# A change to a kernel

A Trainium2 kernel in raw Bass. Each change is traced through the code before it is run; then its result is given, and at the end why.

## The inputs

The reference program's inputs, by name, type and shape:

~~~text
x: float32 [16, 512, 128]
adj: float32 [16, 512, 512]
nodemask: float32 [16, 512]
L0_gnn_weight: float32 [256, 128]
L0_gnn_bias: float32 [128]
L0_ffn_router_w: float32 [32, 128]
L0_ffn_router_b: float32 [32]
L0_ffn_W1: float32 [32, 128, 32]
L0_ffn_b1: float32 [32, 32]
L0_ffn_W2: float32 [32, 32, 128]
L0_ffn_b2: float32 [32, 128]
L1_gnn_W: float32 [128, 128]
L1_gnn_b: float32 [128]
L1_gnn_a1: float32 [128]
L1_gnn_a2: float32 [128]
L1_gnn_att_b: float32 []
L1_ffn_gamma: float32 [128]
L1_ffn_beta: float32 [128]
L1_ffn_Wr: float32 [128, 8]
L1_ffn_br: float32 [8]
L1_ffn_W1: float32 [8, 128, 256]
L1_ffn_b1: float32 [8, 256]
L1_ffn_W2: float32 [8, 256, 128]
L1_ffn_b2: float32 [8, 128]
~~~

## The kernel

This version passes the check below. Parts that the changes do not touch are left out, as marked.

~~~python
from collections import namedtuple
from contextlib import ExitStack
import numpy as np
import concourse.bass as bass
from concourse import mybir
ALU = mybir.AluOpType
ACT = mybir.ActivationFunctionType
F32 = mybir.dt.float32
F32R = mybir.dt.float32r
BF16 = mybir.dt.bfloat16
AX_X = mybir.AxisListType.X
P = 128
G = 16
NT = 4
N = NT * P
D = 128
E0, H0 = 32, 32
E1, H1 = 8, 256
C0N = E0 * H0 // P
C1N = E1 * H1 // P
# ... lines 21 to 23 left out
CW = 256
# ... lines 25 to 35 left out
def graph(n):
    return Graph(n // 2, n % 2)
def number(g):
    return g.pair * 2 + g.par
def before(g):
    return Graph(g.pair, 0) if g.par else Graph(g.pair - 1, 1)
class Signal:
    def __init__(self, sem, each=1):
        self.sem, self.each = sem, each
# ... lines 45 to 53 stand in the diff
            return ctx.enter_context(nc.sbuf_tensor(name, shape, dt))
        def ps(name, shape, dt=F32):
            return ctx.enter_context(nc.psum_tensor(name, shape, dt))
        def sig(name, each=1):
            return Signal(ctx.enter_context(nc.semaphore(name)), each)
        def sigs(name, n):
            return [sig(f"{name}{i}") for i in range(n)]
        small = sb("small", [P, SMALL])
        cbf = sb("cbf", [P, P + C0N * P + E1 * P], BF16)
        ident_b = cbf[:, 0:P]
        off_w = [cbf[:, P + c * P:P + (c + 1) * P] for c in range(C0N)]
        pick_w = [cbf[:, P + (C0N + e) * P:P + (C0N + e + 1) * P] for e in range(E1)]
# ... lines 66 to 72 stand in the diff
        rw0 = [sb(f"rw0_{s}", [P, E0], F32R) for s in "hl"]
# ... lines 74 to 86 stand in the diff
        mask2 = sb("mask2", [P, G * NT])
        mcur = sb("mcur", [P, NT])
# ... lines 89 to 103 stand in the diff
        xg_h = sb("xg_h", [P, 2, N], F32R)
# ... lines 105 to 111 stand in the diff
        sc0 = sb("sc0", [P, NT, E0])
        m0 = sb("m0", [P, 2, NT])
# ... lines 114 to 119 stand in the diff
        sgm = sb("sgm", [P, NT, N])
        att = sb("att", [P, NT, N])
        den = sb("den", [P, 4, NT])
        lg1 = sb("lg1", [P, NT, E1])
        r1 = sb("r1", [P, 12, NT, E1])
# ... lines 125 to 133 stand in the diff
        two = ps("two", [P, NT, CW])
        tr = ps("tr", [P, N])
        acc0 = ps("acc0", [P, N])
        tr_b = tr[:, 0:N // 2].bitcast(BF16)
        small_in, cbf_in, w0up_in, w1up_in, w0dn_in, w1dn_in = (sig(n) for n in (
            "small_in", "cbf_in", "w0up_in", "w1up_in", "w0dn_in", "w1dn_in"))
        x_in, adj_in, res_out = sigs("x_in", 2), sigs("adj_in", 2), sigs("res_out", 2)
        set0_ok, set1_ok, set2_ok, set_pool, v_ps, c_ps = sig("set0_ok"), sig("set1_ok"), sig("set2_ok"), sig("set_pool"), sig("v_ps"), sig("c_ps")
# ... lines 142 to 144 left out
        xt_hi, xt_lo = sigs("xt_hi", 4), sigs("xt_lo", 4)
# ... lines 146 to 148 left out
        lg0_ps, pick0, sel0_ps, sel0_ok = sig("lg0_ps"), sig("pick0", 7), sig("sel0_ps"), sig("sel0_ok")
        up0_ps, h0_ok, dn0_ps, yo0_ok, yot0_ps, x2_ok = (
            sig("up0_ps", C0N), sig("h0_ok", C0N), sig("dn0_ps", C0N), sig("yo0_ok"), sig("yot0_ps"), sig("x2_ok"))
        s1_ps, h_ps, s2_ok, hsb_ok = sig("s1_ps"), sig("h_ps"), sig("s2_ok"), sig("hsb_ok")
        sgm_ok, att_ok, agg1_ps, den_ok, x3_ok = (
            sig("sgm_ok", NT), sig("att_ok", NT), sig("agg1_ps"), sig("den_ok", 4), sig("x3_ok"))
        lg1_ps, pick1, pow1, w3_ps, w3_ok = (
            sig("lg1_ps"), sig("pick1", 21), sig("pow1"), sig("w3_ps"), sig("w3_ok"))
        wb_ps, up1_ps, gel_ok, hm_ok, dn1_ps, yo1_ok, yot1_ps, res_ok = (
# ... lines 158 to 163 stand in the diff
            def at(f):
                stage(*[graph(n) if 0 <= n < G else None for n in range(f, f + 5)])
            for f in range(-4, 3):
                at(f)
            with eng.Fori(1, 1 + (G - 8) // 2) as i:
# ... lines 169 to 173 left out
        def _(eng):
            def wait(s, g, k=None):
                eng.wait_ge(s.sem, s.after(g, k))
            def load_x(g):
                eng.dma_start(xa[:, g.par], x_d[bass.ds(number(g), 1)].rearrange("g p t d -> p (g t) d")
                              ).then_inc(x_in[g.par].sem, 16)
            def load_adj(g, j):
                eng.dma_start(adj[:, g.par, j], adj_d[bass.ds(number(g), 1), :, j].rearrange("g p n -> p (g n)")
                              ).then_inc(adj_in[g.par].sem, 16)
            def store(g):
                wait(res_ok, g)
                eng.dma_start(out_d[bass.ds(number(g), 1)].rearrange("g p t d -> p (g t) d"), res[:, g.par]
                              ).then_inc(res_out[g.par].sem, 16)
            load_x(graph(0))
            eng.dma_start(small[:, :], small_d).then_inc(small_in.sem, 16)
            for j in range(NT):
# ... lines 190 to 202 stand in the diff
                        wait(att_ok, b, j + 1)
                        load_adj(a, j)
                if a and number_after(a, 2) is not None:
                    wait(x1_ok, a)
                    load_x(number_after(a, 2))
                if f and not (isinstance(f.pair, int) and number(f) == 0):
# ... lines 209 to 215 left out
            for par in range(2):
                eng.wait_ge(res_out[par].sem, 16 * (G // 2))
        @block.gpsimd
        def _(eng):
            def wait(s, g, k=None):
                eng.wait_ge(s.sem, s.after(g, k))
# ... lines 222 to 224 left out
            eng.memset(hsb[:, :, D:D + 1], 1.0).then_inc(set_pool.sem, 1)
            eng.wait_ge(set_pool.sem, SET_POOL)
# ... lines 227 to 245 stand in the diff
            def wait(s, g, k=None):
                eng.wait_ge(s.sem, s.after(g, k))
            def three(out, lhs, rhs, start, stop):
                mm(out, lhs[0], rhs[0], start=start, stop=False)
                mm(out, lhs[0], rhs[1], start=False, stop=False)
                return mm(out, lhs[1], rhs[0], start=False, stop=stop)
            eng.wait_ge(small_in.sem, 16)
            mm(two[:, 0, 0:D + 2], col("w1n"), col("a1a2"), start=True, stop=True).then_inc(v_ps.sem, 1)
            mm(two[:, 2, 0:2], col("brep"), col("a1a2", D - 1, D + 1), start=True, stop=True).then_inc(c_ps.sem, 1)
# ... lines 255 to 257 left out
            def first(g):
                return isinstance(g.pair, int) and number(g) == 0
            def turn(l, g, t_free):
                wait(xn_ok[l], g)
                for s, h in t_free:
                    wait(s, h)
                for t in range(NT):
                    last = nc.tensor.transpose(tr[:, t * P:(t + 1) * P], xn[l][:, t, :], col("ident"))
                last.then_inc(xt_ps[l].sem, 1)
            def project0(g, two_free):
                wait(xt_hi[0], g)
                wait(xt_lo[0], g)
                for s, h in two_free:
                    wait(s, h)
                for t in range(NT):
                    x = [xt_h[0][:, t * P:(t + 1) * P], xt_l[0][:, t * P:(t + 1) * P]]
                    last = three(two[:, t, 0:2 * D], x, [wg0[0][:, :], wg0[1][:, :]], True, True)
                last.then_inc(y_ps.sem, 1)
            def gather(g, weights, values, done):
                for t in range(NT):
                    for k in range(NT):
                        last = mm(two[:, t, 0:D + 1], weights[:, k, t * P:(t + 1) * P], values[:, k, :],
                                  start=(k == 0), stop=(k == NT - 1))
                last.then_inc(done.sem, 1)
            def route(g, x, w, n, done):
                for t in range(NT):
                    xs = [x[0][:, t * P:(t + 1) * P], x[1][:, t * P:(t + 1) * P]]
                    last = three(tr[:, t * n:(t + 1) * n], xs, [w[0][:, :], w[1][:, :]], True, True)
                last.then_inc(done.sem, 1)
            def turn_b(src, done):
                for t in range(NT):
                    last = nc.tensor.transpose(tr_b[:, t * P:(t + 1) * P], src[:, t, :], ident_b)
                last.then_inc(done.sem, 1)
            def back(g, src, done):
                for t in range(NT):
# ... lines 293 to 315 stand in the diff
            def unit(n, f, k):
                kind, u = UNITS[n]
                if kind == "K":
                    if k:
                        if u == 0:
                            wait(sel0_ok, k)
                        up_free(n, f, k)
# ... lines 323 to 330 stand in the diff
                    if u == 0:
                        wait(xt_hi[3], f)
                        wait(xt_lo[3], f)
                    up_free(n, f, k)
                    w = [w1up[0][:, u * P:(u + 1) * P], w1up[1][:, u * P:(u + 1) * P]]
                    three(up[n % 2][:, :], w, [xg_h[:, f.par, :], xg_l[:, f.par, :]], True, True
                          ).then_inc(up1_ps.sem, 1)
                    if u % 2 == 1:
                        if u == 1:
                            wait(w3_ok, f)
                            if prev:
                                wait(hm_ok, prev)
                        else:
# ... lines 344 to 393 stand in the diff
                    wait(s2_ok, b)
                    if a:
                        wait(z_ok, a)
                    wait(att_ok, b)
                    gather(b, att, hsb, agg1_ps)
# ... lines 399 to 401 left out
                if a:
                    wait(z_ok, a)
                    if b:
                        wait(x3_ok, b)
# ... lines 406 to 441 stand in the diff
                        wait(w3_ok, b)
# ... lines 443 to 460 stand in the diff
        def _(eng):
            act = nc.scalar.activation
            def wait(s, g, k=None):
                eng.wait_ge(s.sem, s.after(g, k))
            eng.wait_ge(small_in.sem, 16)
            def first(g):
                return isinstance(g.pair, int) and number(g) == 0
            def hi(l, g):
                wait(xt_ps[l], g)
                act(xt_h[l][:, :], tr[:, :], ACT.Copy).then_inc(xt_hi[l].sem, 1)
            def unit(n, f, k):
                kind, u = UNITS[n]
# ... lines 473 to 536 stand in the diff
            v = nc.vector
            def wait(s, g, k=None):
                eng.wait_ge(s.sem, s.after(g, k))
            def first(g):
                return isinstance(g.pair, int) and number(g) == 0
            step_n = [0]
            def step(ins):
                step_n[0] += 1
                ins.then_inc(set_step.sem, 1)
                eng.wait_ge(set_step.sem, step_n[0])
            def split(pair, src):
                step(v.tensor_copy(pair[0], src))
                step(v.tensor_tensor(pair[1], src, pair[0].bitcast(F32), ALU.subtract))
# ... lines 550 to 564 stand in the diff
            split([wg0[0][:, :], wg0[1][:, :]], col("wg0"))
            split([rw0[0][:, :], rw0[1][:, :]], col("rw0"))
            eng.wait_ge(v_ps.sem, 1)
            eng.wait_ge(c_ps.sem, 1)
            split([wv1[0][:, :], wv1[1][:, :]], two[:, 0, 0:D])
            split([wg1[0][:, D:D + 1], wg1[1][:, D:D + 1]], two[:, 0, D:D + 1])
            step(v.tensor_scalar(score_c[:, :], two[:, 2, 0:1], col("attb"), None, ALU.add))
            v.tensor_tensor(score_c[:, :], two[:, 2, 1:2], score_c[:, :], ALU.add).then_inc(set0_ok.sem, 1)
            def set_up_1():
                v.memset(w3[:, :, :], 0.0)
                v.memset(wg1[0][:, D + 1:D + 2].bitcast(F32), 0.0)
                v.memset(wg1[1][:, D + 1:D + 2].bitcast(F32), 0.0)
                bias_parts(0, "b20", b20[:, :])
# ... lines 578 to 592 stand in the diff
                    last = v.bn_stats(st[:, l, t], x[:, t, :])
                last.then_inc(stats[l].sem, 1)
                wait(stats[l], g)
                even, odd = st[:, l, :, 0:3], st[:, l, :, 3:6]
                v.tensor_tensor(mv[:, l, :, 0:2], even[:, :, 1:3], odd[:, :, 1:3], ALU.add)
                v.tensor_tensor(mv[:, l, :, 2], even[:, :, 1], odd[:, :, 1], ALU.subtract
                                ).then_inc(moments[l].sem, 1)
                wait(moments[l], g, 1)
                v.tensor_scalar(mv[:, l, :, 3], mv[:, l, :, 0], 0.5, None, ALU.mult)
                v.scalar_tensor_tensor(mv[:, l, :, 4], mv[:, l, :, 2], 0.25, mv[:, l, :, 2], ALU.mult, ALU.mult)
                v.tensor_scalar(mv[:, l, :, 5], mv[:, l, :, 1], 1.0 / D, LN_EPS, ALU.mult, ALU.add
                                ).then_inc(moments[l].sem, 1)
                wait(moments[l], g, 2)
                v.tensor_tensor(ve[:, l], mv[:, l, :, 4], mv[:, l, :, 5], ALU.add).then_inc(veps[l].sem, 1)
            def norm_b(l, g, x):
                wait(rstd_ok[l], g)
                for t in range(NT):
                    last = v.tensor_scalar(xn[l][:, t, :], x[:, t, :], mv[:, l, t, 3:4], rstd[:, l, t:t + 1],
                                           ALU.subtract, ALU.mult)
                last.then_inc(xn_ok[l].sem, 1)
            def lo(l, g):
                wait(xt_hi[l], g)
                v.tensor_tensor(xt_l[l][:, :], tr[:, :], xt_h[l][:, :].bitcast(F32), ALU.subtract
                                ).then_inc(xt_lo[l].sem, 1)
# ... lines 617 to 625 stand in the diff
                    if u:
                        HM(u - 1, f)
                    elif not first(f):
                        HM(C1N - 1, before(f))
# ... lines 630 to 633 left out
            def result(g):
                wait(yot1_ps, g)
                if not (isinstance(g.pair, int) and number(g) < 2):
                    eng.wait_ge(res_out[g.par].sem, g.pair * 16)
                v.tensor_tensor(res[:, g.par], tr[:, :].rearrange("p (t d) -> p t d", t=NT), x3[:, g.par], ALU.add
                                ).then_inc(res_ok.sem, 1)
            def scores(j, b):
                wait(sgm_ok, b, j + 1)
                v.scalar_tensor_tensor(att[:, j], sgm[:, j], mcur[:, j:j + 1], adj[:, b.par, j], ALU.mult, ALU.mult
                                       ).then_inc(att_ok.sem, 1)
            def attended(b):
                wait(agg1_ps, b)
                v.tensor_tensor(den[:, 0], two[:, :, D], mcur[:, :], ALU.mult).then_inc(den_ok.sem, 1)
                wait(den_ok, b, 1)
                v.tensor_scalar(den[:, 1], den[:, 0], SUM_EPS, None, ALU.add).then_inc(den_ok.sem, 1)
                wait(den_ok, b, 2)
                v.reciprocal(den[:, 2], den[:, 1]).then_inc(den_ok.sem, 1)
                wait(den_ok, b, 3)
                v.tensor_tensor(den[:, 3], den[:, 2], m2cur[:, :], ALU.mult).then_inc(den_ok.sem, 1)
# ... lines 653 to 659 stand in the diff
                wait(agg0_ps, a)
                v.tensor_scalar(deg[:, 0], two[:, :, D], SUM_EPS, None, ALU.add).then_inc(deg_ok.sem, 1)
                wait(deg_ok, a, 1)
# ... lines 663 to 673 stand in the diff
                wait(lg1_ps, b)
                done = [0]
                def step(ins):
                    done[0] += 1
                    ins.then_inc(pick1.sem, 1)
                    wait(pick1, b, done[0])
# ... lines 680 to 691 left out
            def two_weights(b):
                done = [11]
                def step(ins):
                    done[0] += 1
                    ins.then_inc(pick1.sem, 1)
                    wait(pick1, b, done[0])
# ... lines 698 to 710 left out
                v.tensor_tensor(r1[:, 11], r1[:, 10], W[:, :, 0, 1], ALU.subtract).then_inc(w3_step.sem, 1)
# ... lines 712 to 716 left out
            def best_one(a):
                wait(lg0_ps, a)
                done = [0]
                def step(ins):
                    done[0] += 1
                    ins.then_inc(pick0.sem, 1)
                    wait(pick0, a, done[0])
                step(v.tensor_tensor(lg0[:, :, :], tr[:, 0:NT * E0].rearrange("p (t e) -> p t e", t=NT),
                                      rows("rb0", E0), ALU.add))
                step(v.tensor_reduce(m0[:, 0], lg0[:, :, :], AX_X, ALU.max))
                step(v.tensor_tensor(eq0[:, :, :], lg0[:, :, :], spread(m0[:, 0], E0), ALU.is_equal))
                step(v.tensor_tensor(sc0[:, :, :], eq0[:, :, :], rows("rank0", E0), ALU.mult))
                step(v.tensor_reduce(m0[:, 1], sc0[:, :, :], AX_X, ALU.max))
                S = sel0[:, :, :].rearrange("p t (r e) -> p t r e", e=E0)
                v.tensor_tensor(S[:, :, 0], sc0[:, :, :], spread(m0[:, 1], E0), ALU.is_equal)
                step(v.tensor_tensor(S[:, :, 3], sc0[:, :, :], spread(m0[:, 1], E0), ALU.not_equal))
                v.tensor_copy(S[:, :, 1], S[:, :, 0])
# ... lines 734 to 752 stand in the diff
                    v.tensor_tensor(zsb[:, :, :], two[:, :, D:2 * D], rows("g0row", D), ALU.add
                                    ).then_inc(z_ok.sem, 1)
# ... lines 755 to 819 stand in the diff
                    if number(nx) == 2:
                        set_up_2()
            run(stage, eng)
            HM(C1N - 1, graph(G - 1))
            result(graph(G - 1))
# ... lines 825 to 886 left out
~~~

## The check

Each version is built for the chip and then run in the instruction-level simulator with its race detector on. The run must end, and the outputs must be finite and agree with the reference within bounds. A version can fail by a data race, a semaphore race, a deadlock, NaN or inf, wrong values, a read of memory that it has not written, or a refusal by the build. The simulator fills memory that was never written with NaN and refuses most reads of bytes that still belong to an earlier tile.

## Change 1, to the kernel above

~~~diff
--- before.py
+++ after.py
@@ -45,9 +45,10 @@
     def after(self, g, k=None):
         k = self.each if k is None else k
         return g.pair * (2 * self.each) + (g.par * self.each + k)
-UNITS = [("F", n // 2) if n % 2 == 0 else ("K", n // 2) for n in range(2 * C0N)] + [
-    ("F", u) for u in range(C0N, C1N)]
-SLOT = {what: n for n, what in enumerate(UNITS)}
+K_SLOTS = (1, 3, 6, 8, 11, 13, 16, 18)
+_F = iter(range(C1N))
+UNITS = [("K", K_SLOTS.index(n)) if n in K_SLOTS else ("F", next(_F)) for n in range(C0N + C1N)]
+F_LAG, K_LAG = 3, 2
 def build(nc, small_d, cbf_d, w0up_d, w1up_d, w0dn_d, w1dn_d, x_d, adj_d, out_d):
     with ExitStack() as ctx:
         def sb(name, shape, dt=F32):
@@ -66,7 +67,6 @@
         def col(name, a=None, b=None):
             lo, hi = COL[name]
             return small[:, lo + (a or 0):(hi if b is None else lo + b)]
-        stage_w = sb("stage_w", [P, E1 * H1])
         wg0 = [sb(f"wg0_{s}", [P, 2 * D], F32R) for s in "hl"]
         wg1 = [sb(f"wg1_{s}", [P, D + 2], F32R) for s in "hl"]
         wv1 = [sb(f"wv1_{s}", [P, P], F32R) for s in "hl"]
@@ -74,13 +74,13 @@
         rw1 = [sb(f"rw1_{s}", [P, E1], F32R) for s in "hl"]
         w0up = [sb(f"w0up_{s}", [P, E0 * H0], F32R) for s in "hl"]
         w1up = [sb(f"w1up_{s}", [P, E1 * H1], F32R) for s in "hl"]
-        w0dn = sb("w0dn", [P, C0N, D])
-        w1dn = sb("w1dn", [P, C1N, D])
+        w0dn = [sb(f"w0dn_{s}", [P, E0 * H0], F32R) for s in "hl"]
+        w1dn = [sb(f"w1dn_{s}", [P, E1 * H1], F32R) for s in "hl"]
         b20 = sb("b20", [P, D], BF16)
         b21 = sb("b21", [P, D], BF16)
-        bpart = sb("bpart", [P, 2, 3, D], BF16)
-        brest = sb("brest", [P, 2, 2, D])
-        bsum = sb("bsum", [P, 2, 2, D])
+        bpart = sb("bpart", [P, 3, D], BF16)
+        brest = sb("brest", [P, 2, D])
+        bsum = sb("bsum", [P, 2, D])
         half = sb("half", [P, NT])
         e_tile = sb("e_tile", [P, NT])
         score_c = sb("score_c", [P, 1])
@@ -89,15 +89,15 @@
         m2cur = sb("m2cur", [P, NT])
         xa = sb("xa", [P, 2, NT, D])
         adj = sb("adj", [P, 2, NT, N])
-        x1 = sb("x1", [P, 2, NT, D])
-        x2 = sb("x2", [P, 2, NT, D])
+        x12 = sb("x12", [P, 2, NT, D])
         x3 = sb("x3", [P, 2, NT, D])
         res = sb("res", [P, 2, NT, D])
         st = sb("st", [P, 4, NT, 6])
         mv = sb("mv", [P, 4, NT, 6])
         ve = sb("ve", [P, 4, NT])
         rstd = sb("rstd", [P, 4, NT])
-        xn = [sb(f"xn{i}", [P, NT, D]) for i in range(4)]
+        xn = [sb(f"xn{i}", [P, NT, D]) for i in range(3)]
+        xn.append(xn[1])
         xt_h = [sb(f"xt_h{i}", [P, N], F32R) for i in range(3)]
         xt_l = [sb(f"xt_l{i}", [P, N], F32R) for i in range(3)]
         xg = sb("xg", [P, N])
@@ -105,7 +105,6 @@
         xg_l = sb("xg_l", [P, 2, N], F32R)
         ysb = sb("ysb", [P, NT, D + 1])
         zsb = sb("zsb", [P, NT, D])
-        usb = sb("usb", [P, NT, D])
         deg = sb("deg", [P, 2, NT])
         lg0 = sb("lg0", [P, NT, E0])
         eq0 = sb("eq0", [P, NT, E0])
@@ -114,6 +113,7 @@
         sel0 = sb("sel0", [P, NT, P], BF16)
         sel0_t = sb("sel0_t", [P, N], BF16)
         h0 = sb("h0", [P, 2, N])
+        h0_h, h0_l = (sb(f"h0_{s}", [P, 4, N], F32R) for s in "hl")
         yo0 = sb("yo0", [P, N])
         hsb = sb("hsb", [P, NT, D + 1])
         s2c = sb("s2c", [P, NT])
@@ -125,9 +125,12 @@
         q1 = sb("q1", [P, 12, NT])
         w3 = sb("w3", [P, NT, P], BF16)
         w3_t = sb("w3_t", [P, 2, N], BF16)
-        gel = sb("gel", [P, 4, N])
         hm = sb("hm", [P, 4, N])
+        hm_h, hm_l = (sb(f"hm_{s}", [P, 4, N], F32R) for s in "hl")
         yo1 = sb("yo1", [P, N])
+        stage_w = hm[:, :, :].rearrange("p (a b) n -> p a (b n)", a=2)
+        stage_w1up = sgm[:, :, :].rearrange("p t n -> p (t n)")
+        stage_w1dn = att[:, :, :].rearrange("p t n -> p (t n)")
         up = [ps(f"up{i}", [P, N]) for i in range(2)]
         acc1 = ps("acc1", [P, N])
         wb = ps("wb", [P, N])
@@ -158,6 +161,8 @@
             sig("wb_ps", E1), sig("up1_ps", C1N), sig("gel_ok", C1N), sig("hm_ok", C1N), sig("dn1_ps", C1N),
             sig("yo1_ok"), sig("yot1_ps"), sig("res_ok"))
         set_step, mcur_ok, w3_step = sig("set_hi"), sig("mcur_ok", 2), sig("w3_step", 3)
+        w0hi_ok, w1hi_ok, w0lo_ok, w1lo_ok = sig("w0hi_ok"), sig("w1hi_ok"), sig("w0lo_ok"), sig("w1lo_ok")
+        h0_lo, hm_hi, hm_lo = sig("h0_lo", C0N), sig("hm_hi", C1N), sig("hm_lo", C1N)
         SET_POOL = 4
         block = ctx.enter_context(nc.Block())
         def run(stage, eng):
@@ -190,13 +195,12 @@
                 load_adj(graph(0), j)
             load_x(graph(1))
             eng.dma_start(cbf[:, :], cbf_d).then_inc(cbf_in.sem, 16)
-            eng.dma_start(stage_w[:, 0:E0 * H0], w0up_d).then_inc(w0up_in.sem, 16)
-            eng.dma_start(w0dn[:, :, :], w0dn_d).then_inc(w0dn_in.sem, 16)
+            eng.dma_start(stage_w[:, 0], w0up_d).then_inc(w0up_in.sem, 16)
+            eng.dma_start(stage_w[:, 1], w0dn_d).then_inc(w0dn_in.sem, 16)
             for j in range(NT):
                 load_adj(graph(1), j)
-            eng.wait_ge(set1_ok.sem, 1)
-            eng.dma_start(stage_w[:, :], w1up_d).then_inc(w1up_in.sem, 16)
-            eng.dma_start(w1dn[:, :, :], w1dn_d).then_inc(w1dn_in.sem, 16)
+            eng.dma_start(stage_w1up, w1up_d).then_inc(w1up_in.sem, 16)
+            eng.dma_start(stage_w1dn, w1dn_d).then_inc(w1dn_in.sem, 16)
             def stage(f, b, k, a, nx):
                 if b and a:
                     for j in range(NT):
@@ -227,19 +231,58 @@
             def inv_std(l, g):
                 wait(veps[l], g)
                 eng.tensor_tensor(rstd[:, l], ve[:, l], half[:, :], ALU.pow).then_inc(rstd_ok[l].sem, 1)
+            def unit(n, f, k):
+                kind, u = UNITS[n]
+                if kind == "K":
+                    if k:
+                        wait(h0_ok, k, u + 1)
+                        if u >= 4:
+                            wait(dn0_ps, k, u - 3)
+                        eng.tensor_tensor(h0_l[:, u % 4, :], h0[:, u % 2, :], h0_h[:, u % 4, :].bitcast(F32),
+                                          ALU.subtract).then_inc(h0_lo.sem, 1)
+                elif f:
+                    if u:
+                        hm_low(u - 1, f)
+                    elif not (isinstance(f.pair, int) and number(f) == 0):
+                        hm_low(C1N - 1, before(f))
+            def hm_low(u, f):
+                wait(hm_hi, f, u + 1)
+                if u >= 4:
+                    wait(dn1_ps, f, u - 3)
+                eng.tensor_tensor(hm_l[:, u % 4, :], hm[:, u % 4, :], hm_h[:, u % 4, :].bitcast(F32),
+                                  ALU.subtract).then_inc(hm_lo.sem, 1)
+            def units(lo, hi, f, k):
+                for n in range(lo, hi):
+                    unit(n, f, k)
             def stage(f, b, k, a, nx):
+                units(0, 9, f, k)
+                if nx:
+                    inv_std(0, nx)
+                units(9, 10, f, k)
                 if b:
                     inv_std(3, b)
+                units(10, 13, f, k)
                 if a:
                     inv_std(1, a)
+                units(13, 17, f, k)
                 if b:
                     wait(pick1, b, 11)
                     eng.tensor_tensor(q1[:, 6], e_tile[:, :], q1[:, 5], ALU.pow).then_inc(pow1.sem, 1)
+                units(17, 23, f, k)
                 if k:
                     inv_std(2, k)
-                if nx:
-                    inv_std(0, nx)
+                units(23, 24, f, k)
+                if nx and isinstance(nx.pair, int):
+                    if number(nx) == 1:
+                        low_weights(w0dn, stage_w[:, 1], w0hi_ok, w0lo_ok)
+                    if number(nx) == 2:
+                        low_weights(w1dn, stage_w1dn, w1hi_ok, w1lo_ok)
+            def low_weights(pair, src, high, done):
+                eng.wait_ge(high.sem, 1)
+                eng.tensor_tensor(pair[1][:, :], src, pair[0][:, :].bitcast(F32), ALU.subtract
+                                  ).then_inc(done.sem, 1)
             run(stage, eng)
+            hm_low(C1N - 1, graph(G - 1))
         @block.tensor
         def _(eng):
             mm = nc.tensor.matmul
@@ -293,23 +336,27 @@
                     last = nc.tensor.transpose(tr[:, t * P:(t + 1) * P], src[:, t * P:(t + 1) * P], col("ident"))
                 last.then_inc(done.sem, 1)
             def up_free(n, f, k):
-                if n < 2:
-                    if f and not first(f):
+                if f is None:
+                    if UNITS[n][1] >= 1:
+                        wait(h0_ok, k, UNITS[n][1])
+                elif n < 2:
+                    if not first(f):
                         wait(gel_ok, before(f), C1N + n - 1)
                 elif UNITS[n - 2][0] == "F":
-                    if f:
-                        wait(gel_ok, f, UNITS[n - 2][1] + 1)
+                    wait(gel_ok, f, UNITS[n - 2][1] + 1)
                 elif k:
                     wait(h0_ok, k, UNITS[n - 2][1] + 1)
             def k_down(c, k):
-                wait(h0_ok, k, c + 1)
-                last = mm(acc0[:, :], w0dn[:, c, :], h0[:, c % 2, :], start=(c == 0), stop=False)
+                wait(h0_lo, k, c + 1)
+                w = [w0dn[0][:, c * P:(c + 1) * P], w0dn[1][:, c * P:(c + 1) * P]]
+                last = three(acc0[:, :], w, [h0_h[:, c % 4, :], h0_l[:, c % 4, :]], c == 0, False)
                 if c == C0N - 1:
                     last = mm(acc0[:, :], b20[:, :], sel0_t[:, :], start=False, stop=True)
                 last.then_inc(dn0_ps.sem, 1)
             def f_down(u, f):
-                wait(hm_ok, f, u + 1)
-                last = mm(acc1[:, :], w1dn[:, u, :], hm[:, u % 4, :], start=(u == 0), stop=False)
+                wait(hm_lo, f, u + 1)
+                w = [w1dn[0][:, u * P:(u + 1) * P], w1dn[1][:, u * P:(u + 1) * P]]
+                last = three(acc1[:, :], w, [hm_h[:, u % 4, :], hm_l[:, u % 4, :]], u == 0, False)
                 if u == C1N - 1:
                     last = mm(acc1[:, :], b21[:, :], w3_t[:, f.par, :], start=False, stop=True)
                 last.then_inc(dn1_ps.sem, 1)
@@ -323,8 +370,8 @@
                         w = [w0up[0][:, u * P:(u + 1) * P], w0up[1][:, u * P:(u + 1) * P]]
                         three(up[n % 2][:, :], w, [xt_h[1][:, :], xt_l[1][:, :]], True, False)
                         mm(up[n % 2][:, :], off_w[u], sel0_t[:, :], start=False, stop=True).then_inc(up0_ps.sem, 1)
-                        if u >= 1:
-                            k_down(u - 1, k)
+                        if u >= K_LAG:
+                            k_down(u - K_LAG, k)
                     return
                 prev = before(f) if f and not first(f) else None
                 if f:
@@ -344,50 +391,48 @@
                             wait(hm_ok, f, u - 1)
                         mm(wb[:, :], pick_w[u // 2], w3_t[:, f.par, :], start=True, stop=True
                            ).then_inc(wb_ps.sem, 1)
-                if u < 2:
+                if u < F_LAG:
                     if prev:
-                        f_down(C1N - 2 + u, prev)
+                        f_down(C1N - F_LAG + u, prev)
                 elif f:
-                    if u == 2 and prev:
+                    if u == F_LAG and prev:
                         wait(yo1_ok, prev)
-                    f_down(u - 2, f)
+                    f_down(u - F_LAG, f)
             def stage(f, b, k, a, nx):
                 prev = before(f) if f and not first(f) else None
                 if k and first(k):
                     eng.wait_ge(set1_ok.sem, 1)
-                    eng.wait_ge(w0dn_in.sem, 16)
+                    eng.wait_ge(w0lo_ok.sem, 1)
                 if f and first(f):
                     eng.wait_ge(set2_ok.sem, 1)
-                    eng.wait_ge(w1dn_in.sem, 16)
+                    eng.wait_ge(w1lo_ok.sem, 1)
                 unit(0, f, k)
-                if b:
-                    turn(2, b, [(sel0_ok, k)] if k else [])
+                if a:
+                    turn(0, a, [(sel0_ok, k)] if k else [])
                 unit(1, f, k)
-                if a:
-                    turn(0, a, [(xt_lo[2], b)] if b else [(sel0_ok, k)] if k else [])
+                if b:
+                    turn(2, b, [(xt_lo[0], a)] if a else [(sel0_ok, k)] if k else [])
                 unit(2, f, k)
+                unit(3, f, k)
                 if b:
                     wait(xt_hi[2], b)
                     wait(xt_lo[2], b)
-                    if a:
-                        wait(xt_lo[0], a)
                     three(tr[:, :], [wv1[0][:, :], wv1[1][:, :]], [xt_h[2][:, :], xt_l[2][:, :]], True, True
                           ).then_inc(s1_ps.sem, 1)
                     for t in range(NT):
                         x = [xt_h[2][:, t * P:(t + 1) * P], xt_l[2][:, t * P:(t + 1) * P]]
                         last = three(two[:, t, 0:D + 2], x, [wg1[0][:, :], wg1[1][:, :]], True, True)
                     last.then_inc(h_ps.sem, 1)
-                unit(3, f, k)
                 unit(4, f, k)
+                unit(5, f, k)
                 if a:
                     project0(a, [(hsb_ok, b), (s2_ok, b)] if b else [])
-                unit(5, f, k)
+                unit(6, f, k)
                 if prev:
                     wait(yo1_ok, prev)
                     if b:
                         wait(sgm_ok, b)
                     back(prev, yo1, yot1_ps)
-                unit(6, f, k)
                 unit(7, f, k)
                 if b:
                     wait(hsb_ok, b)
@@ -406,36 +451,42 @@
                     eng.wait_ge(adj_in[a.par].sem, (a.pair + 1) * (16 * NT))
                     gather(a, adj[:, a.par], ysb, agg0_ps)
                 unit(11, f, k)
+                if b:
+                    turn(3, b, [(res_ok, prev)] if prev else [])
                 unit(12, f, k)
-                if b:
-                    turn(3, b, [(res_ok, prev)] if prev else [])
                 unit(13, f, k)
-                unit(14, f, k)
                 if b:
                     wait(xt_hi[3], b)
                     wait(xt_lo[3], b)
                     route(b, [xg_h[:, b.par, :], xg_l[:, b.par, :]], rw1, E1, lg1_ps)
+                unit(14, f, k)
                 unit(15, f, k)
+                unit(16, f, k)
+                unit(17, f, k)
+                unit(18, f, k)
                 if a:
                     if b:
                         wait(pick1, b, 1)
                     turn(1, a, [])
-                unit(16, f, k)
-                unit(17, f, k)
+                if k:
+                    k_down(C0N - 2, k)
+                unit(19, f, k)
+                if b:
+                    wait(pick1, b)
+                    if a:
+                        wait(xt_hi[1], a)
+                        wait(xt_lo[1], a)
+                    turn_b(w3, w3_ps)
                 if k:
                     k_down(C0N - 1, k)
+                unit(20, f, k)
                 if a:
                     wait(xt_hi[1], a)
                     wait(xt_lo[1], a)
+                    if b:
+                        wait(w3_ok, b)
                     route(a, [xt_h[1], xt_l[1]], rw0, E0, lg0_ps)
-                unit(18, f, k)
-                unit(19, f, k)
-                if b:
-                    wait(pick1, b)
-                    if a:
-                        wait(pick0, a, 1)
-                    turn_b(w3, w3_ps)
-                unit(20, f, k)
+                unit(21, f, k)
                 if k:
                     wait(yo0_ok, k)
                     if b:
@@ -443,18 +494,17 @@
                     if a:
                         wait(pick0, a, 1)
                     back(k, yo0, yot0_ps)
-                unit(21, f, k)
                 unit(22, f, k)
+                unit(23, f, k)
                 if a:
                     wait(pick0, a)
                     if k:
                         wait(x2_ok, k)
                     turn_b(sel0, sel0_ps)
-                unit(23, f, k)
             run(stage, eng)
             g = graph(G - 1)
-            f_down(C1N - 2, g)
-            f_down(C1N - 1, g)
+            for u in range(C1N - F_LAG, C1N):
+                f_down(u, g)
             wait(yo1_ok, g)
             back(g, yo1, yot1_ps)
         @block.scalar
@@ -473,64 +523,85 @@
                 if kind == "K":
                     if k:
                         wait(up0_ps, k, u + 1)
+                        if u >= 4:
+                            wait(dn0_ps, k, u - 3)
                         if u >= 2:
-                            wait(dn0_ps, k, u - 1)
+                            wait(h0_lo, k, u - 1)
+                        act(h0_h[:, u % 4, :], up[n % 2][:, :], ACT.Relu, bias=col("b0", u, u + 1))
                         act(h0[:, u % 2, :], up[n % 2][:, :], ACT.Relu, bias=col("b0", u, u + 1)
                             ).then_inc(h0_ok.sem, 1)
                 elif f:
                     wait(up1_ps, f, u + 1)
                     if u >= 4:
-                        wait(hm_ok, f, u - 3)
+                        wait(hm_lo, f, u - 3)
                     elif not first(f):
-                        wait(hm_ok, before(f), C1N + u - 3)
-                    act(gel[:, u % 4, :], up[n % 2][:, :], ACT.Gelu, bias=col("b1", u, u + 1)
+                        wait(hm_lo, before(f), C1N + u - 3)
+                    act(hm[:, u % 4, :], up[n % 2][:, :], ACT.Gelu, bias=col("b1", u, u + 1)
                         ).then_inc(gel_ok.sem, 1)
+                    if u:
+                        high(u - 1, f)
+                    elif not first(f):
+                        high(C1N - 1, before(f))
+            def high(u, f):
+                wait(hm_ok, f, u + 1)
+                if u >= 4:
+                    wait(dn1_ps, f, u - 3)
+                act(hm_h[:, u % 4, :], hm[:, u % 4, :], ACT.Copy).then_inc(hm_hi.sem, 1)
             def out1(g):
                 wait(dn1_ps, g)
                 act(yo1[:, :], acc1[:, :], ACT.Copy).then_inc(yo1_ok.sem, 1)
             def stage(f, b, k, a, nx):
                 unit(0, f, k)
+                if a:
+                    hi(0, a)
+                unit(1, f, k)
                 if b:
                     hi(2, b)
-                unit(1, f, k)
-                if a:
-                    hi(0, a)
                 unit(2, f, k)
-                if f and not first(f):
-                    out1(before(f))
                 unit(3, f, k)
                 if b:
                     wait(s2_ok, b)
                     wait(s1_ps, b)
                     for j in range(NT):
                         act(sgm[:, j, :], tr[:, :], ACT.Sigmoid, bias=s2c[:, j:j + 1]).then_inc(sgm_ok.sem, 1)
-                for n in range(4, 14):
+                unit(4, f, k)
+                if f and not first(f):
+                    out1(before(f))
+                for n in range(5, 13):
                     unit(n, f, k)
                 if b:
                     wait(xg_ok, b)
                     act(xg_h[:, b.par, :], xg[:, :], ACT.Copy).then_inc(xt_hi[3].sem, 1)
-                unit(14, f, k)
-                unit(15, f, k)
+                for n in range(13, 19):
+                    unit(n, f, k)
                 if a:
                     hi(1, a)
-                unit(16, f, k)
-                unit(17, f, k)
-                unit(18, f, k)
+                unit(19, f, k)
+                if b:
+                    wait(w3_ps, b)
+                    act(w3_t[:, b.par, :], tr_b, ACT.Copy).then_inc(w3_ok.sem, 1)
+                unit(20, f, k)
                 if k:
                     wait(dn0_ps, k)
                     act(yo0[:, :], acc0[:, :], ACT.Relu).then_inc(yo0_ok.sem, 1)
-                unit(19, f, k)
-                if b:
-                    wait(w3_ps, b)
-                    act(w3_t[:, b.par, :], tr_b, ACT.Copy).then_inc(w3_ok.sem, 1)
-                unit(20, f, k)
                 unit(21, f, k)
                 unit(22, f, k)
+                unit(23, f, k)
                 if a:
                     wait(sel0_ps, a)
                     act(sel0_t[:, :], tr_b, ACT.Copy).then_inc(sel0_ok.sem, 1)
-                unit(23, f, k)
+                if nx and isinstance(nx.pair, int):
+                    if number(nx) == 1:
+                        high_weights(w0up, stage_w[:, 0], w0up_in)
+                        high_weights(w0dn, stage_w[:, 1], w0dn_in).then_inc(w0hi_ok.sem, 1)
+                    if number(nx) == 2:
+                        high_weights(w1up, stage_w1up, w1up_in)
+                        high_weights(w1dn, stage_w1dn, w1dn_in).then_inc(w1hi_ok.sem, 1)
+            def high_weights(pair, src, loaded):
+                eng.wait_ge(loaded.sem, 16)
+                return act(pair[0][:, :], src, ACT.Copy)
             run(stage, eng)
+            high(C1N - 1, graph(G - 1))
             out1(graph(G - 1))
         @block.vector
         def _(eng):
@@ -550,15 +621,15 @@
             def bias_parts(n, name, out):
                 def rows_of(r):
                     return col("part", 3 * n + r, 3 * n + r + 1)
-                step(v.tensor_copy(bpart[:, n, 0], col(name)))
-                step(v.tensor_tensor(brest[:, n, 0], col(name), bpart[:, n, 0], ALU.subtract))
-                step(v.tensor_copy(bpart[:, n, 1], brest[:, n, 0]))
-                step(v.tensor_tensor(brest[:, n, 1], brest[:, n, 0], bpart[:, n, 1], ALU.subtract))
-                step(v.tensor_copy(bpart[:, n, 2], brest[:, n, 1]))
-                step(v.tensor_scalar(bsum[:, n, 0], bpart[:, n, 0], rows_of(0), None, ALU.mult))
-                step(v.scalar_tensor_tensor(bsum[:, n, 1], bpart[:, n, 1], rows_of(1), bsum[:, n, 0],
+                step(v.tensor_copy(bpart[:, 0], col(name)))
+                step(v.tensor_tensor(brest[:, 0], col(name), bpart[:, 0], ALU.subtract))
+                step(v.tensor_copy(bpart[:, 1], brest[:, 0]))
+                step(v.tensor_tensor(brest[:, 1], brest[:, 0], bpart[:, 1], ALU.subtract))
+                step(v.tensor_copy(bpart[:, 2], brest[:, 1]))
+                step(v.tensor_scalar(bsum[:, 0], bpart[:, 0], rows_of(0), None, ALU.mult))
+                step(v.scalar_tensor_tensor(bsum[:, 1], bpart[:, 1], rows_of(1), bsum[:, 0],
                                             ALU.mult, ALU.add))
-                step(v.scalar_tensor_tensor(out, bpart[:, n, 2], rows_of(2), bsum[:, n, 1], ALU.mult, ALU.add))
+                step(v.scalar_tensor_tensor(out, bpart[:, 2], rows_of(2), bsum[:, 1], ALU.mult, ALU.add))
             def mask_of(g, m):
                 return m[:, bass.ds(number(g) * NT, NT)]
             eng.wait_ge(small_in.sem, 16)
@@ -578,15 +649,13 @@
                 split([wg1[0][:, 0:D], wg1[1][:, 0:D]], col("w1t"))
                 split([rw1[0][:, :], rw1[1][:, :]], col("rw1"))
                 v.tensor_tensor(mask2[:, :], col("mask"), col("mask"), ALU.mult)
-                eng.wait_ge(w0up_in.sem, 16)
-                step(v.tensor_copy(w0up[0][:, :], stage_w[:, 0:E0 * H0]))
-                v.tensor_tensor(w0up[1][:, :], stage_w[:, 0:E0 * H0], w0up[0][:, :].bitcast(F32), ALU.subtract
+                eng.wait_ge(w0hi_ok.sem, 1)
+                v.tensor_tensor(w0up[1][:, :], stage_w[:, 0], w0up[0][:, :].bitcast(F32), ALU.subtract
                                 ).then_inc(set1_ok.sem, 1)
             def set_up_2():
                 bias_parts(1, "b21", b21[:, :])
-                eng.wait_ge(w1up_in.sem, 16)
-                step(v.tensor_copy(w1up[0][:, :], stage_w[:, :]))
-                v.tensor_tensor(w1up[1][:, :], stage_w[:, :], w1up[0][:, :].bitcast(F32), ALU.subtract
+                eng.wait_ge(w1hi_ok.sem, 1)
+                v.tensor_tensor(w1up[1][:, :], stage_w1up, w1up[0][:, :].bitcast(F32), ALU.subtract
                                 ).then_inc(set2_ok.sem, 1)
             def norm_a(l, g, x):
                 for t in range(NT):
@@ -617,9 +686,7 @@
             def HM(u, f):
                 wait(gel_ok, f, u + 1)
                 wait(wb_ps, f, u // 2 + 1)
-                if u >= 4:
-                    wait(dn1_ps, f, u - 3)
-                v.tensor_tensor(hm[:, u % 4, :], gel[:, u % 4, :], wb[:, :], ALU.mult).then_inc(hm_ok.sem, 1)
+                v.tensor_tensor(hm[:, u % 4, :], hm[:, u % 4, :], wb[:, :], ALU.mult).then_inc(hm_ok.sem, 1)
             def unit(n, f):
                 kind, u = UNITS[n]
                 if kind == "F" and f:
@@ -653,7 +720,7 @@
                 wait(den_ok, b)
                 for t in range(NT):
                     last = v.scalar_tensor_tensor(x3[:, b.par, t], two[:, t, 0:D], den[:, 3, t:t + 1],
-                                                  x2[:, b.par, t], ALU.mult, ALU.add)
+                                                  x12[:, b.par, t], ALU.mult, ALU.add)
                 last.then_inc(x3_ok.sem, 1)
                 wait(x3_ok, b)
             def aggregated(a):
@@ -663,11 +730,11 @@
                 v.reciprocal(deg[:, 1], deg[:, 0]).then_inc(deg_ok.sem, 1)
                 wait(deg_ok, a)
                 for t in range(NT):
-                    last = v.scalar_tensor_tensor(usb[:, t], two[:, t, 0:D], deg[:, 1, t:t + 1], zsb[:, t],
+                    last = v.scalar_tensor_tensor(x12[:, a.par, t], two[:, t, 0:D], deg[:, 1, t:t + 1], zsb[:, t],
                                                   ALU.mult, ALU.add)
                 last.then_inc(u_ok.sem, 1)
                 wait(u_ok, a)
-                v.scalar_tensor_tensor(x1[:, a.par], usb[:, :, :], 0.0, xa[:, a.par], ALU.max, ALU.add
+                v.scalar_tensor_tensor(x12[:, a.par], x12[:, a.par], 0.0, xa[:, a.par], ALU.max, ALU.add
                                        ).then_inc(x1_ok.sem, 1)
                 wait(x1_ok, a)
             def best_two(b):
@@ -734,19 +801,20 @@
                 step(v.tensor_copy(S[:, :, 2], S[:, :, 0]))
             def stage(f, b, k, a, nx):
                 unit(0, f)
+                if a:
+                    lo(0, a)
                 if b:
                     lo(2, b)
-                if a:
-                    lo(0, a)
                 unit(2, f)
                 if b:
+                    v.tensor_copy(mcur[:, :], mask_of(b, col("mask"))).then_inc(mcur_ok.sem, 1)
+                    v.tensor_copy(m2cur[:, :], mask_of(b, mask2)).then_inc(mcur_ok.sem, 1)
                     wait(h_ps, b)
                     v.tensor_scalar(s2c[:, :], two[:, :, D], score_c[:, 0:1], None, ALU.add).then_inc(s2_ok.sem, 1)
                     v.tensor_tensor(hsb[:, :, 0:D], two[:, :, 0:D], rows("g1row", D), ALU.add
                                     ).then_inc(hsb_ok.sem, 1)
-                    v.tensor_copy(mcur[:, :], mask_of(b, col("mask"))).then_inc(mcur_ok.sem, 1)
-                    v.tensor_copy(m2cur[:, :], mask_of(b, mask2)).then_inc(mcur_ok.sem, 1)
                 unit(4, f)
+                unit(5, f)
                 if a:
                     wait(y_ps, a)
                     v.tensor_copy(ysb[:, :, 0:D], two[:, :, 0:D])
@@ -755,65 +823,61 @@
                 if b:
                     wait(mcur_ok, b)
                     eng.wait_ge(adj_in[b.par].sem, (b.pair + 1) * (16 * NT))
-                    scores(0, b)
-                    scores(1, b)
-                unit(6, f)
-                if b:
-                    scores(2, b)
-                    scores(3, b)
+                    for j in range(NT):
+                        scores(j, b)
+                unit(7, f)
                 if f and not first(f):
                     result(before(f))
-                unit(8, f)
+                if nx:
+                    eng.wait_ge(x_in[nx.par].sem, (nx.pair + 1) * 16)
+                    norm_a(0, nx, xa[:, nx.par])
+                unit(9, f)
                 if b:
                     attended(b)
                     norm_a(3, b, x3[:, b.par])
+                if nx:
+                    norm_b(0, nx, xa[:, nx.par])
                 unit(10, f)
                 if b:
                     norm_b(3, b, x3[:, b.par])
                 unit(12, f)
-                if a:
-                    aggregated(a)
-                    norm_a(1, a, x1[:, a.par])
                 if b:
                     wait(xt_ps[3], b)
                     v.tensor_scalar(xg[:, :], tr[:, :], col("gamma"), col("beta"), ALU.mult, ALU.add
                                     ).then_inc(xg_ok.sem, 1)
                 if a:
-                    norm_b(1, a, x1[:, a.par])
+                    aggregated(a)
+                    norm_a(1, a, x12[:, a.par])
                 if b:
                     wait(xt_hi[3], b)
                     v.tensor_tensor(xg_l[:, b.par, :], xg[:, :], xg_h[:, b.par, :].bitcast(F32), ALU.subtract
                                     ).then_inc(xt_lo[3].sem, 1)
                 unit(14, f)
+                if a:
+                    norm_b(1, a, x12[:, a.par])
+                unit(15, f)
                 if b:
                     best_two(b)
-                unit(16, f)
+                unit(17, f)
+                if b:
+                    two_weights(b)
                 if a:
                     lo(1, a)
-                unit(17, f)
-                if b:
-                    two_weights(b)
-                unit(18, f)
-                if a:
-                    best_one(a)
                 unit(19, f)
                 unit(20, f)
+                if a:
+                    best_one(a)
+                unit(21, f)
                 if k:
                     wait(yot0_ps, k)
-                    v.tensor_tensor(x2[:, k.par], tr[:, :].rearrange("p (t d) -> p t d", t=NT), x1[:, k.par], ALU.add
+                    v.tensor_tensor(x12[:, k.par], tr[:, :].rearrange("p (t d) -> p t d", t=NT), x12[:, k.par], ALU.add
                                     ).then_inc(x2_ok.sem, 1)
                     wait(x2_ok, k)
-                    norm_a(2, k, x2[:, k.par])
-                unit(21, f)
-                if nx:
-                    eng.wait_ge(x_in[nx.par].sem, (nx.pair + 1) * 16)
-                    norm_a(0, nx, xa[:, nx.par])
+                    norm_a(2, k, x12[:, k.par])
+                unit(22, f)
+                unit(23, f)
                 if k:
-                    norm_b(2, k, x2[:, k.par])
-                unit(22, f)
-                if nx:
-                    norm_b(0, nx, xa[:, nx.par])
-                unit(23, f)
+                    norm_b(2, k, x12[:, k.par])
                 if nx and isinstance(nx.pair, int):
                     if number(nx) == 1:
                         set_up_1()
~~~

### Trace

1. The diff, hunk by hunk.
- `UNITS`: K units go to slots 1, 3, 6, 8, 11, 13, 16, 18 and 16 F units fill the other slots; `F_LAG, K_LAG = 3, 2`.
- Buffers: `stage_w` becomes a view of `hm`, `stage_w1up` of `sgm`, `stage_w1dn` of `att`. `w0dn` and `w1dn` become high/low F32R pairs. `x1`, `x2`, `usb` merge into `x12`, `xn[3]` is `xn[1]`, `gel` merges into `hm`. `h0_h/l` and `hm_h/l` are new.
- Semaphores: `w0hi_ok`, `w1hi_ok`, `w0lo_ok`, `w1lo_ok`, `h0_lo`, `hm_hi`, `hm_lo`.
- Sync: all four weight loads are issued at the start, with no wait on `set1_ok`.
- GpSimd: low halves of `h0` and `hm`, plus `low_weights`.
- Tensor: three-term down projections, moved turns and routes, waits on `w0lo_ok` and `w1lo_ok`.
- Scalar: two Relu writes, Gelu into `hm`, `high`, `high_weights`.
- Vector: in-place `HM`, reordered stage, one set of bias scratch, set-up without the high copies.

2. Sizes of the views. `hm` is [128, 4, 512]; with `a=2` it gives two rows of 1024, equal to `E0 * H0`. `sgm` and `att` flatten to 2048, equal to `E1 * H1`. The shapes fit the weight pairs. Whether `w0dn_d` is declared flat or as [P, C0N, D] lies in the lines left out, so the DMA's shape match is not judged.

3. Stage numbering. `at(f)` passes graphs f, f+1, f+2, f+3, f+4 as f, b, k, a, nx. f=-4: nx=0. f=-3: a=0, nx=1. f=-2: k=0, a=1, nx=2. f=-1: b=0, k=1, a=2, nx=3. f=0: everything is present. W0 is therefore split at the end of f=-3 and W1 at the end of f=-2.

4. Is `hm` free when Gelu first writes it? The first Gelu is at f=0. Its `up1_ps` comes from Tensor, which at k=0 (f=-2) waited `w0lo_ok` and `set1_ok`. These follow the GpSimd and Vector reads of both halves. Scalar's own reads end with `w0hi_ok`, which GpSimd and Vector wait for before theirs, so the same chain covers them. `hm` is ordered.

5. Is `sgm` free at its first sigmoid? That is at f=-1 with b=0, after `wait(s2_ok, b)`. Vector issues `s2_ok` after `set_up_2`, which read `stage_w1up` at the end of f=-2, and the Vector queue is strict FIFO. Scalar's own read by `high_weights(w1up, ...)` comes before `w1hi_ok`, which `set_up_2` waits for, so `s2_ok` covers it too. GpSimd does not read `sgm`. This alias holds.

6. Is `att` free at its first score? Its readers are Scalar's `high_weights(w1dn, stage_w1dn, w1dn_in)` and GpSimd's `low_weights(w1dn, stage_w1dn, w1hi_ok, w1lo_ok)`, both at the end of f=-2. The writer is Vector's `scores(j, b)` at f=-1, b=0. Scalar is covered: Vector's `set_up_2` waits `w1hi_ok`, attached to the w1dn copy. GpSimd's read ends with `w1lo_ok`, and the only wait on that is `if f and first(f): eng.wait_ge(w1lo_ok.sem, 1)` on Tensor, at f=0. That is one stage after the score writes.

7. Could another chain order them? An increment by GpSimd after `low_weights` would have to reach Vector before `scores(0, b)`.
- GpSimd at f=-1 first issues `h0_lo` for k=1, u=0..3 in `units(0, 9)`, then `inv_std(0, nx)`.
- Vector before the scores waits `xt_hi[0]`, `xt_hi[2]`, `h_ps`, `y_ps`, `mcur_ok`, `adj_in` and `sgm_ok`. The first `rstd_ok` wait, `norm_b(0, nx)`, comes after the scores.
- Tensor issues s1 and h after unit 3, and `project0` (`y_ps`) after unit 5. Its first `h0_lo` wait is `k_down(0, k)`, reached when u >= `K_LAG`, at u=2, slot 6. That is after `project0`.
- Tensor's units 1 and 3 at k=1, with f absent, wait `sel0_ok` and `h0_ok(k, 1)`, both from Scalar.
- Scalar's sigmoids come after unit 3. Its K units 0 and 1 skip `if u >= 2: wait(h0_lo, ...)`; its first such wait is in unit 6.
- `adj_in[0]` for graph 0 came from a load at start-up.

8. Older GpSimd increments do not help. At f=-2, Vector's `norm_b(2, k=0)` needs `rstd_ok[2]`, which GpSimd issues in `inv_std(2, k)`, immediately before `low_weights`. `xn_ok[2]` for b=0 rests on that increment only. An earlier increment does not say that a later instruction has finished. So the read of `att` by GpSimd and the writes by Vector have no ordering path.

9. How close are they in time? Both `low_weights(w1dn)` and Vector's w1up subtraction start on `w1hi_ok`. The Trainium skill puts a two-input GpSimd fp32 `tensor_tensor` over 2048 elements at about 4.5 µs, against 2.3 µs on VectorE. They also share a read interface. Scores follow several further steps, so the values may well survive in practice. That makes no edge: the engines have independent streams ordered only by semaphores.

10. Remaining places.
- The `h0` ring: `h0_h` slot u%4 waits `dn0_ps(k, u-3)`; `h0` slot u%2 waits `h0_lo(k, u-1)`. For the next graph, `wait(dn0_ps, k)` before `yo0` closes both.
- The `hm` ring: Gelu at u waits `hm_lo` of u-4, so both `high` and `hm_low` have read the slot. At u=0..3 of a later graph `hm_lo(before, C1N+u-3)` gives counts 13..16, correct.
- `hm_h` slots for u<4 follow `dn1_ps` of the previous graph: `high(0, f)` is issued in F unit 1 at slot 2, but Scalar's `out1`, which waits `dn1_ps(prev)`, comes after unit 4. Slot 0 last held u=12, and Tensor consumes u=12 in the last F unit. Gelu 1 at f needs `up1_ps`, issued on Tensor later than `f_down(12)`, so slot 0 is ordered; the following slots shift alike.
- `up` reuse with f absent: `wait(h0_ok, k, u)` frees the bank, since only K units use it.
- Set-up at f=-3: Scalar copies w0, then Vector and GpSimd wait `w0hi_ok`; Tensor waits at f=-2. No cycle appears before f=-1.

11. Weighing. The run should get through f=-4 to f=-2. At f=-1 the first `scores` writes `att` while GpSimd's low split of W1 down may still be reading it, with no semaphore path between the two on any schedule. A detector that follows ordering should report it. The main uncertainties are the unseen DRAM shape of `w0dn_d`, which could be refused at build, and a detector that misses accesses distant in time. The forecast is a data race on `att`.

Verdict before the run: it fails with a data race (chance of passing: 17 in 100).

### Result

The version failed with a data race.

~~~text
RaceCondition: Single-core race (core 0)
WRITE(att) without proper synchronization with prior op READ(att) which is Pool instruction #25, but this WRITE is only synchronized with Pool instructions through #24.
Prior Instruction I-307 :  PL TensorTensor wait:S[w1hi_ok]>=1 out=[dt.float32r@w1dn_l_set:[[2048, 128], [1, 2048]]] in=[dt.float32@att_set:[[2048, 128], [1, 2048]], dt.float32@w1dn_h_set:[[2048, 128], [1, 2048]]] op=AluOpType.subtract  update:S[w1lo_ok]++1
Current Instruction I-6932 : DVE TensorScalarPtr wait:S[sgm_ok]>=1 out=[dt.float32@att_set:[[2048, 128], [1, 512]]] in=[dt.float32@sgm_set:[[2048, 128], [1, 512]], dt.float32@mcur_set:[[4, 128], [1, 1]], dt.float32@adj_set:[[4096, 128], [1, 512]]] op0=AluOpType.mult reverse0=False op1=AluOpType.mult reverse1=False apply_transpose=False is_tensor_scalar_addr=False is_scalar_tensor_tensor=True is_tensor_tensor_scan=False negate_second_output=False  update:S[att_ok]++1
~~~

## Trying a fix

Steps 6 to 8 found this fault. I-307 is the `low_weights` read of `stage_w1dn`, Pool instruction #25, which increments `w1lo_ok`. I-6932 is the first write in `scores`, ordered only through #24. A repair must make Vector wait for `w1lo_ok` before `scores(0, b)` of graph 0.

~~~diff
--- before.py
+++ after.py
@@ -823,4 +823,6 @@
                 if b:
                     wait(mcur_ok, b)
+                    if first(b):
+                        eng.wait_ge(w1lo_ok.sem, 1)
                     eng.wait_ge(adj_in[b.par].sem, (b.pair + 1) * (16 * NT))
                     for j in range(NT):
~~~

Vector's wait for `w1lo_ok` puts every write of `att` after GpSimd's read. It cannot close a cycle: `low_weights` needs only `w1hi_ok`, which rests on Scalar and the loads, and GpSimd issues it one stage earlier. The count 1 is reached once and never reset. The later rings and PSUM turns, recounted, also look ordered. What remains is a fault in full steady stages that this early stop hid, or one in left-out lines; passing is likely. Chance of passing: 84 in 100.

The patched version passed the check.

The run confirms the cure: with Vector's wait on `w1lo_ok` the check passes; the patched version was not run on a chip. The wait sits in `if first(b)`, so it is issued once, before graph 0's scores. The try's "must" is too strict: a wait by Vector on any increment ordered after the read, directly or through a chain, would also order the writes. The forecast's "needs only `w1hi_ok`" leaves out queue order: GpSimd and Scalar also wait there on Vector and Tensor, as in `veps` and `sel0_ps`. Those waits belong to f=-2 or earlier stages and the new wait to f=-1, so no cycle arises.

## Why change 1 failed

The deciding rule is in the Trainium skill's architecture overview: each engine runs its own instruction stream, and only semaphores order one against another. A wait therefore covers the instruction that raised the semaphore and what is ordered before it, not a later read on that engine. Before the change `att` was never a staging buffer: `w1dn_d` was loaded straight into `w1dn`, and GpSimd did not read `att`. The hazard is real on a chip: if the late read met the scores, `w1dn[1]` would take wrong low parts.

The trace in hindsight. The forecast before the run was right. Steps 6 to 8 decided it, and they hold: Tensor's wait at f=0 was the sole wait on `w1lo_ok`, and the newest GpSimd increment that reaches Vector comes before the read.

Step 2's doubt about the shape of `w0dn_d`, which rested on left-out lines, is settled: the build succeeded. Step 9's "the values may well survive in practice" is a guess, not run. Step 5's claim about `sgm` and the ring counts of step 10 agree with the patched version, which ran to the end with no further race.

To carry over. When a staging buffer is turned into a view of a working buffer, list every engine that reads the staged data and check that the first new writer comes after each of those reads: by a wait, directly or through a chain, on an increment made by the read or ordered after its completion (an increment on a trailing nop is not enough), or, where it is on the same engine, by such a wait or an explicit drain. A wait on the high-half copy does not cover another engine's low-half subtraction.
